# A change to a kernel

A Trainium2 kernel in raw Bass. Each change is traced through the code before it is run; then its result is given, and at the end why.

## The inputs

The reference program's inputs, by name, type and shape:

~~~text
L0_attn_x: float32 [2, 2048, 256]
L0_attn_qkv_w: float32 [768, 256]
L0_attn_qkv_b: float32 [768]
L0_attn_out_w: float32 [256, 256]
L0_attn_out_b: float32 [256]
L0_ffn_router_w0: float32 [256, 32]
L0_ffn_wg0: float32 [32, 256, 128]
L0_ffn_wu0: float32 [32, 256, 128]
L0_ffn_wd0: float32 [32, 128, 256]
L0_ffn_router_w1: float32 [256, 32]
L0_ffn_wg1: float32 [32, 256, 128]
L0_ffn_wu1: float32 [32, 256, 128]
L0_ffn_wd1: float32 [32, 128, 256]
L1_attn_Wq: float32 [256, 256]
L1_attn_Wk: float32 [256, 256]
L1_attn_Wv: float32 [256, 256]
L1_attn_Wb: float32 [256, 16]
L1_attn_Wg: float32 [256, 16]
L1_attn_Wo: float32 [256, 256]
L1_attn_bo: float32 [256]
L1_attn_ln1_g: float32 [256]
L1_attn_ln1_b: float32 [256]
L1_attn_ln2_g: float32 [256]
L1_attn_ln2_b: float32 [256]
L1_attn_w1: float32 [256, 1024]
L1_attn_b1: float32 [1024]
L1_attn_w2: float32 [1024, 256]
L1_attn_b2: float32 [256]
L1_ffn_norm_g: float32 [256]
L1_ffn_norm_b: float32 [256]
L1_ffn_slot_g: float32 [256]
L1_ffn_slot_b: float32 [256]
L1_ffn_scale: float32 [1]
L1_ffn_slot_embeds: float32 [16, 64, 256]
L1_ffn_Wg: float32 [16, 256, 512]
L1_ffn_bg: float32 [16, 512]
L1_ffn_Wu: float32 [16, 256, 512]
L1_ffn_bu: float32 [16, 512]
L1_ffn_Wd: float32 [16, 512, 256]
L1_ffn_bd: float32 [16, 256]
~~~

## The kernel

This version passes the check below. Parts that the changes do not touch are left out, as marked.

~~~python
from contextlib import ExitStack
import numpy as np
import concourse.bass as bass
from concourse import mybir
F32 = mybir.dt.float32
BF16 = mybir.dt.bfloat16
I32 = mybir.dt.int32
U32 = mybir.dt.uint32
ALU = mybir.AluOpType
ACT = mybir.ActivationFunctionType
X = mybir.AxisListType.X
P = 128
D = 256
KD = D // P
B = 2
S = 2048
T = B * S
NT = T // P
ST = S // P
H = 16
HD = D // H
EPS = 1e-5
class Steps:
    def __init__(self, sem, per=1, ahead=2):
        self.sem, self.per, self.ahead = sem, per, ahead
    def prime(self, eng):
        eng.sem_inc(self.sem, self.per * self.ahead)
    def at(self, t, j=None):
        return t * self.per + (self.ahead * self.per + (self.per if j is None else j))
    def before(self, t, back=None):
        back = self.ahead if back is None else back
        return t * self.per + (self.ahead - back + 1) * self.per
class Transfers:
    def __init__(self, sems, per=1, soft=False):
        self.sems, self.per, self.primed, self.ring = sems, per, 0 if soft else 32, len(sems)
    def prime(self, eng):
        for s in self.sems:
            eng.sem_inc(s, 32 * self.per)
    def at(self, t, p):
        step = 32 // self.ring
        return t * (step * self.per) + (self.primed + 32 - step * p) * self.per
# ... lines 42 to 45 left out
    def before(self, t, p):
        step = 32 // self.ring
        return t * (step * self.per) + (32 - step * p) * self.per
def hold(eng, gate):
    eng.sem_inc(gate, 1)
# ... lines 51 to 65 left out
class Semaphores:
# ... lines 67 to 72 left out
    def take(self, name, soft=False):
        if soft:
            return self.lasting.enter_context(self.nc.semaphore(name))
# ... lines 76 to 80 left out
            def _(sp):
                for sem in self.taken:
                    sp.sem_clear(sem)
        self.ctx.close()
        self.taken = []
class Phase:
    def __init__(self, nc, name, sems):
        self.nc, self.name, self.sems, self.ctx = nc, name, sems, ExitStack()
# ... lines 89 to 93 left out
    def sb(self, name, shape, dt=F32):
        return self.ctx.enter_context(self.nc.sbuf_tensor(f"{self.name}_{name}", shape, dt))
    def ps(self, name, shape, dt=F32):
        return self.ctx.enter_context(self.nc.psum_tensor(f"{self.name}_{name}", shape, dt))
    def sem(self, name, soft=False):
        return self.sems.take(f"{self.name}_{name}", soft)
    def steps(self, name, per=1, ahead=2):
        return Steps(self.sem(name), per, ahead)
    def transfers(self, name, per=1, soft=False, ring=2):
        return Transfers([self.sem(f"{name}{p}", soft) for p in range(ring)], per, soft)
# ... lines 104 to 111 left out
        def _(pool):
            pool.memset(ident[:, :], 0.0).then_inc(zeroed, 1)
            pool.wait_ge(zeroed, 1)
            pool.affine_select(out=ident[:, :], in_=ident[:, :], compare_op=ALU.not_equal, fill=1.0,
                               base=0, pattern=[[-1, P]], channel_multiplier=1).then_inc(made, 1)
            pool.wait_ge(made, 1)
GT = 4
GP = GT * P
# ... lines 120 to 166 left out
        gate = ph.sem("gate")
# ... lines 168 to 181 left out
        block = ph.block()
        @block.sync
        def _(sp):
            x_landed.prime(sp)
            sp.dma_start(w_in[:, :, :], qkv_w.rearrange("(c p) d -> p c d", p=P)).then_inc(w_in_landed, 16)
            sp.dma_start(bias[:, :], row_broadcast(qkv_b)).then_inc(consts_in, 16)
            sp.dma_start(rope_sb[:, :, :, :], rope).then_inc(consts_in, 16)
            def load(t, p):
                sp.wait_ge(norm.sem, norm.before(t))
                hold(sp, gate)
                sp.dma_start(x_in[:, p, :, :], x[bass.ds(t * GP, GP), :].rearrange("(n q) c -> q n c", q=P)).then_inc(x_landed.sems[p], 32)
            staged(sp, N, load)
# ... lines 194 to 289 left out
def phase_attention(nc, sems, qk_sb, v_sb, o_sb, ident, ident_bf, zeros, slots_x, slots_y, zeroed):
    PARTS = 3
    PAIRS = 6 * HD
# ... lines 293 to 306 stand in the diff
    UI = ITEMS // CH
    QI = UI // GS
    LEAD = 6
    with Phase(nc, "att", sems) as ph:
        k_stack = ph.sb("k_stack", [P, 2, ST, ROWS], BF16)
        q_stack = ph.sb("q_stack", [P, 2, ST, PAIRS], BF16)
# ... lines 313 to 319 stand in the diff
        sums = ph.sb("sums", [P, NT, H])
        maxes = ph.sb("maxes", [P, 2, ST, CH])
# ... lines 322 to 329 stand in the diff
        set_up = ph.sem("set_up")
# ... lines 331 to 333 left out
        gate = ph.sem("gate")
        turned = ph.steps("turned", KINDS)
        kept = ph.steps("kept", KINDS)
        max_scores = ph.steps("max_scores", ITEMS)
        reduced = ph.steps("reduced", ITEMS)
        max_found = ph.steps("max_found", CH)
# ... lines 340 to 347 stand in the diff
        o_summed = ph.steps("o_summed", CH)
        o_out = ph.steps("o_out", 2 * CH)
        divided = ph.sem("divided")
        block = ph.block()
        def heads(step):
# ... lines 353 to 357 left out
            def rounds(eng):
# ... lines 359 to 362 left out
                    head(h * 2 + 1, h, 1, 2)
# ... lines 364 to 369 stand in the diff
            return (n, p, c + 1) if c + 1 < CH else (n + 1, 1 - p, 0)
        def item(n, p, j, q):
            i = QI * (j + LEAD) + q
            return (n, p, i) if i < ITEMS else (n + 1, 1 - p, i - ITEMS)
        @block.sync
        def _(sp):
            zero_slots(nc, sp, zeros, slots_x, slots_y, zeroed)
            sp.wait_ge(zeroed, 16 * ZEROINGS)
# ... lines 378 to 470 left out
        def _(pe):
# ... lines 472 to 498 left out
            def first_pass(n, p, i):
                tile, c = divmod(i, CH)
                if i == 0:
# ... lines 502 to 530 stand in the diff
                c, g = divmod(j, GS)
                def seek(q):
# ... lines 533 to 542 stand in the diff
                    turn_output(*previous(n, c))
# ... lines 544 to 551 left out
                if g == 3 and (c + 1 < CH or left >= 1):
# ... lines 553 to 565 stand in the diff
                turn_keys(0, 0, g)
# ... lines 567 to 576 left out
        def _(act):
# ... lines 578 to 590 left out
            def keep_output(n, chunk):
                act.wait_ge(pv.sem, pv.at(n, (chunk + 1) * GS))
                act.wait_ge(o_turned.sem, o_turned.at(n, chunk))
                nc.scalar.copy(o_t[:, :], ps_o[:, :]).then_inc(o_kept.sem, 1)
# ... lines 595 to 605 stand in the diff
# ... lines 606 to 622 left out
        def _(v):
# ... lines 624 to 627 left out
            v.memset(k_stack[:, 1, :, PAIRS:ROWS], 1.0).then_inc(set_up, 1)
            v.memset(v_h[:, :, :, HD:VW], 0.0).then_inc(set_up, 1)
            v.wait_ge(set_up, 3)
            v.memset(v_h[:, :, :, HD:HD + 1], 1.0).then_inc(set_up, 1)
# ... lines 632 to 638 stand in the diff
                v.wait_ge(reduced.sem, reduced.at(n, (c + 1) * UI))
                v.wait_ge(max_split.sem, max_split.at(n, 4 * (c - 1)))
                v.tensor_reduce(neg_max[:, c % 2, :], maxes[:, p, c * WT:(c + 1) * WT, :], X, ALU.max,
                                negate=True).then_inc(max_found.sem, 1)
# ... lines 643 to 691 left out
        ps_x = [ph.ps(f"ps_x{k}", [P, GP]) for k in range(KD)]
        ps_y = ph.ps("ps_y", [P, GT, D])
        ps_l = [ph.ps(f"ps_l{i}", [P, GT, 2 * GE]) for i in range(2)]
        gate = ph.sem("gate")
# ... lines 696 to 713 left out
        block = ph.block()
# ... lines 715 to 843 left out
        before = ph.sb("before", [P, NT + 1, GE], BF16)
# ... lines 845 to 865 left out
        block = ph.block()
# ... lines 867 to 957 left out
        def _(act):
            act.wait_ge(step, n["shifted"])
            nc.scalar.activation(work[:, :, :, :], work[:, :, :, :], ACT.Exp).then_inc(exped, 1)
            nc.scalar.activation(gap[:, :, :, :], gap[:, :, :, :], ACT.Exp).then_inc(exped, 1)
# ... lines 962 to 992 left out
    rows = slots_x.shape[0]
# ... lines 994 to 1019 left out
        gate = ph.sem("gate")
# ... lines 1021 to 1031 left out
        stored = ph.transfers("stored")
        block = ph.block()
# ... lines 1034 to 1058 left out
        def _(pool):
            if g == 0:
                for to in range(G):
                    scatter_tokens(pool, to, xn_sb, pos, slots_x, scattered[to])
                pool.wait_ge(scattered[G - 1], 16 * SCATTERS)
# ... lines 1064 to 1113 left out
        def _(v):
            for s in (h_ready, h_t_ready):
                s.prime(v)
            def multiply(t, p):
                v.wait_ge(silu.sem, silu.at(t))
                v.tensor_tensor(h[:, p % 2, :], gs[:, p % 2, :], ps_g[p % 2][:, HID:2 * HID], ALU.mult).then_inc(h_ready.sem, 1)
            def keep_h(t, p):
                v.wait_ge(h_turned.sem, h_turned.at(t))
                v.tensor_copy(h_t[:, p % 2, :], ps_h[p % 2][:, 0:P]).then_inc(h_t_ready.sem, 1)
            staged(v, N, multiply, keep_h, unroll=2 * GT)
PW = 3 * D + 2 * H
# ... lines 1125 to 1154 left out
        gate = ph.sem("gate")
# ... lines 1156 to 1176 left out
        stored = ph.transfers("stored")
        block = ph.block()
# ... lines 1179 to 1338 left out
CL = 16
NC = T // CL
NCB = S // CL
# ... lines 1342 to 1348 stand in the diff
        qk_in = ph.sb("qk_in", [P, 2, 2 * D])
        k_t = ph.sb("k_t", [P, 2, KD, P])
# ... lines 1351 to 1356 stand in the diff
        set_up = ph.sem("set_up")
        landed = ph.transfers("landed")
        turned = ph.steps("turned")
        kept = ph.steps("kept", 3)
        grams = ph.steps("grams", 2)
# ... lines 1362 to 1367 stand in the diff
        @block.sync
# ... lines 1369 to 1374 stand in the diff
                sp.dma_start(qk_in[:, p, :], proj[bass.ds(t * P, P), 0:2 * D]).then_inc(landed.sems[p], 32)
            def store(t, p):
                sp.wait_ge(selected.sem, selected.at(t))
# ... lines 1378 to 1385 stand in the diff
                s.prime(pe)
            def turn(t, p):
                pe.wait_ge(landed.sems[p], landed.at(t, p))
# ... lines 1389 to 1423 left out
        def _(v):
# ... lines 1425 to 1431 left out
            def select(t, p):
                v.wait_ge(stored.sems[p], stored.before(t, p))
                for pair in range(2):
                    got = ps_g[pair][:, :, 0:256].rearrange("q r (x i) -> q r x i", i=32)
# ... lines 1436 to 1438 left out
                    for i in range(2):
                        v.scalar_tensor_tensor(out[:, p, pair, i], got[:, i, :, CL:2 * CL], halves[:, 1:2], tmp[:, pair, i],
                                               ALU.mult, ALU.add).then_inc(selected.sem, 1)
# ... lines 1442 to 1472 stand in the diff
            return x[r // 2 * S:(r // 2 + 1) * S]
        @block.sync
# ... lines 1475 to 1498 stand in the diff
                    load(r + 1)
# ... lines 1500 to 1564 stand in the diff
                v.memset(t_t[:, :, t, :, t], 1.0).then_inc(t_clear, 1)
# ... lines 1566 to 1581 stand in the diff
    with Phase(nc, "mix", sems) as ph:
        pr = ph.sb("pr", [P, LOADS, PW])
        tp_in = ph.sb("tp_in", [P, LOADS, 2 * H, CL])
        fac_in = ph.sb("fac_in", [P, LOADS, 2, H])
        ends = ph.sb("ends", [P, B, H])
        ends_wide = ph.sb("ends_wide", [P, B, H, HD])
        b_gam = ph.sb("b_gam", [P, 2, H])
# ... lines 1589 to 1596 stand in the diff
        ps_e = ph.ps("ps_e", [P, GP])
        gate = ph.sem("gate")
# ... lines 1599 to 1602 left out
        landed = ph.transfers("landed", 3, ring=LOADS)
        wide_t = ph.steps("wide_t", 2, LOADS)
        wide_p = ph.steps("wide_p", 2, LOADS)
        kv_scaled = ph.steps("kv_scaled", 3, LOADS)
# ... lines 1607 to 1617 stand in the diff
# ... lines 1618 to 1621 left out
        def _(sp):
# ... lines 1623 to 1626 left out
            def load(t, p):
# ... lines 1628 to 1635 left out
                sp.dma_start(pr[:, p, :], proj[bass.ds(t * P, P), :]).then_inc(landed.sems[p], 32)
                sp.dma_start(tp_in[:, p].rearrange("q x t -> q (x t)"),
                             t_p[bass.ds(t * P, P)].rearrange("n a r x -> n (a r x)")).then_inc(landed.sems[p], 32)
# ... lines 1639 to 1654 stand in the diff
            qk_scaled.prime(pool)
            pool.wait_ge(ends_in, 16)
            pool.tensor_copy(ends_wide[:, :, :, :], ends[:, :, :].unsqueeze(3).to_broadcast([P, B, H, HD])).then_inc(ends_wid, 1)
            def wide_of(x):
                return x.unsqueeze(2).to_broadcast([P, H, HD])
            def third(p, i):
                return pr[:, p, i * D:(i + 1) * D].rearrange("q (h d) -> q h d", h=H)
            def scale_kv(t, p):
                beta = pr[:, p, 3 * D:3 * D + H]
# ... lines 1664 to 1670 left out
                pool.tensor_tensor(k_v[:, p % 2, :, 0, :], third(p, 1), wide_of(b_gam[:, p % 2, :]), ALU.mult).then_inc(kv_scaled.sem, 1)
            def scale_qk(t, p):
# ... lines 1673 to 1681 stand in the diff
            for s in (firsts, seconds, turned):
                s.prime(pe)
            pe.wait_ge(ends_wid, 1)
            for i in range(B):
                for half in range(KD):
                    c = (i * KD + half) * P
                    mm = pe.transpose(ps_e[:, c:c + P], ends_wide[:, i, half * HALF:(half + 1) * HALF, :].rearrange("q h d -> q (h d)"), ident[:, :])
            mm.then_inc(ends_turned, 1)
            def first(t, p):
# ... lines 1691 to 1696 stand in the diff
                        own = slice(32 * r, 32 * r + 32)
                        mm = pe.matmul(ps_x[p % 2][own, 32 * h:32 * h + 32], wide[own, p % 2, place(h), :, :].rearrange("q a t -> q (a t)"),
                                       k_v[own, p % 2, h, :, :].rearrange("q a d -> q (a d)"), start=True, stop=True, skip_group_check=True)
                mm.then_inc(firsts.sem, 1)
            def second(t, p):
# ... lines 1702 to 1705 left out
                for h in range(H):
                    for r in range(4):
                        own = slice(32 * r, 32 * r + 32)
                        mm = pe.matmul(ps_y[p % 2][own, 32 * h:32 * h + 32], wide[own, p % 2, H + place(h), :, :].rearrange("q a t -> q (a t)"),
# ... lines 1710 to 1719 stand in the diff
            staged(pe, NT, first, second, turn)
        @block.scalar
        def _(act):
# ... lines 1723 to 1727 left out
            def widen_t(t, p):
                act.wait_ge(landed.sems[p], landed.at(t, p))
                act.wait_ge(firsts.sem, firsts.before(t))
                widen(p, slice(0, H), wide_t)
            def keep_x(t, p):
# ... lines 1733 to 1739 stand in the diff
# ... lines 1740 to 1750 left out
# ... lines 1751 to 1765 stand in the diff
    SETS = B * KD
    with Phase(nc, "chain", sems) as ph:
# ... lines 1768 to 1777 left out
        gate = ph.sem("gate")
        cleared = ph.sem("cleared")
# ... lines 1780 to 1787 left out
        stored = ph.transfers("stored", SETS)
        block = ph.block()
# ... lines 1790 to 1792 left out
        def _(sp):
# ... lines 1794 to 1796 left out
            def load(t, p):
# ... lines 1798 to 1800 left out
                for s in range(SETS):
                    b, half = divmod(s, KD)
                    sp.dma_start(k_in[32 * s:32 * s + CL, p, :, :],
                                 k_end.rearrange("(n t) x -> n t x", t=CL)[bass.ds(t * CB + b * NCB, CB)][:, :, half * P:(half + 1) * P].rearrange("n t x -> t n x")).then_inc(k_landed.sems[p], 32)
            def store(t, p):
# ... lines 1806 to 1808 left out
                for s in range(SETS):
                    b, half = divmod(s, KD)
# ... lines 1811 to 1917 left out
        rows = ph.sb("rows", [P, 4, D])
# ... lines 1919 to 1938 left out
        gate = ph.sem("gate")
# ... lines 1940 to 1964 left out
        block = ph.block()
# ... lines 1966 to 2136 left out
        rows = ph.sb("rows", [P, 2, D])
# ... lines 2138 to 2144 left out
        ps = [ph.ps(f"ps{i}", [P, KD, GP]) for i in range(2)]
        ps_b = ph.ps("ps_b", [P, P])
        gate = ph.sem("gate")
# ... lines 2148 to 2157 left out
        block = ph.block()
        HALVES = JT // GT
        @block.sync
        def _(sp):
            sp.dma_start(se[:, :, :, :].rearrange("q a n c -> q (a n) c"),
                         slot_embeds.rearrange("e s d -> (e s) d").rearrange("(n p) c -> p n c", p=P)).then_inc(consts_in, 16)
            sp.dma_start(rows[:, 0, :], row_broadcast(slot_g)).then_inc(consts_in, 16)
            sp.dma_start(rows[:, 1, :], row_broadcast(slot_b)).then_inc(consts_in, 16)
            sp.dma_start(scale_col[:, :], row_broadcast(scale)).then_inc(consts_in, 16)
            for i, vec in enumerate((bg, bu)):
                sp.dma_start(bias_rows[i * SE * FT:(i + 1) * SE * FT, :], vec.rearrange("e (f p) -> (e f) p", p=P)).then_inc(consts_in, 16)
        @block.scalar
        def _(act):
            fetched.prime(act)
            def fetch(t, p):
                act.wait_ge(turned.sem, turned.before(t))
                hold(act, gate)
                nc.scalar.copy(flat(xs[:, p]), flat(xf_sb[:, bass.ds(t * GT, GT), :])).then_inc(fetched.sem, 1)
            staged(act, N, fetch)
# ... lines 2177 to 2244 left out
        ps = [ph.ps(f"ps{i}", [P, GP]) for i in range(TB)]
        ps_r = [ph.ps(f"ps_r{i}", [P, GP]) for i in range(2)]
        gate = ph.sem("gate")
# ... lines 2248 to 2251 left out
        sums = ph.steps("sums")
# ... lines 2253 to 2256 left out
        stored = ph.transfers("stored", TB)
        block = ph.block()
# ... lines 2259 to 2264 left out
        def _(sp):
            stored.prime(sp)
            def store(t, p, b):
                for i in range(TB):
                    sp.wait_ge(kept.sem, kept.at(t, i + 1))
                    hold(sp, gate)
                    sp.dma_start(logits_t[b * TB + i, bass.ds(t - b * JT, 1), :, :].rearrange("a q c -> q (a c)"),
                                 logit[:, p, i, :]).then_inc(stored.sems[p], 32)
            per_sequence(sp, store)
# ... lines 2274 to 2357 left out
        ps_s = ph.ps("ps_s", [P, KD, NS])
        gate = ph.sem("gate")
# ... lines 2360 to 2365 left out
        sums = ph.steps("sums")
# ... lines 2367 to 2369 left out
        block = ph.block()
# ... lines 2371 to 2451 left out
RING = 4
def load_soft_expert(sp, t, p, buffers, weights, landed):
    for dst, src in zip(buffers, weights):
# ... lines 2455 to 2467 left out
        gate = ph.sem("gate")
# ... lines 2469 to 2475 left out
        block = ph.block()
# ... lines 2477 to 2489 left out
        def _(pool):
            fetched.prime(pool)
            def fetch(t, p):
                pool.wait_ge(hiddens.sem, hiddens.before(t))
                hold(pool, gate)
                pool.tensor_copy(cols[:, p, :, :], bias_cols[:, :, bass.ds(t, 1), :].rearrange("q i a f -> q i (a f)")).then_inc(fetched.sem, 1)
            staged(pool, SE, fetch)
# ... lines 2497 to 2565 left out
        gate = ph.sem("gate")
# ... lines 2567 to 2574 left out
        stored = ph.transfers("stored")
        block = ph.block()
# ... lines 2577 to 2594 left out
        def _(pool):
            widened.prime(pool)
            def widen(t, p):
                pool.wait_ge(spread.sem, spread.before(t))
                hold(pool, gate)
                pool.tensor_copy(wide[:, p, :, :], token_neg_max[:, bass.ds(t * GT, GT)].unsqueeze(2).to_broadcast([P, GT, P])).then_inc(widened.sem, 1)
            staged(pool, N, widen)
# ... lines 2602 to 2657 left out
def two_layers(nc, t, out):
    scratch = {}
    for name, shape in (("slots_x", [G * (SLOTS + P), D]), ("slots_y", [G * (SLOTS + P), D]), ("proj", [T, PW]),
                        ("gram", [T, 2 * H * CL]), ("t_p", [T, 2, 2, LW]), ("factors", [T, 2, H]),
                        ("u_o", [T, 2, D]), ("k_end", [T, D]), ("delta_out", [T, D]), ("logits_t", [NT // GT, JT, P, GP])):
        scratch[name] = nc.dram_tensor(name, shape, F32, kind="Internal").ap()
    slots_x, slots_y, proj, gram, t_p, factors, u_o, k_end, delta_out, logits_t = scratch.values()
# ... lines 2665 to 2668 left out
    with ExitStack() as sems, ExitStack() as whole:
        def held(ctx, name, shape, dt=F32):
            return ctx.enter_context(nc.sbuf_tensor(name, shape, dt))
# ... lines 2672 to 2674 left out
        ident = held(whole, "ident", [P, P])
        ident_bf = held(whole, "ident_bf", [P, P], BF16)
        layer = sems.enter_context(Semaphores(nc, sems))
# ... lines 2678 to 2687 left out
                def _(v):
                    v.tensor_copy(ident_bf[:, :], ident[:, :]).then_inc(set_up, 1)
                    v.memset(zeros[:, :], 0.0).then_inc(set_up, 1)
                    v.wait_ge(set_up, 2)
# ... lines 2692 to 2701 left out
                def _(sp):
                    load_gate_up(sp, w_gu, *experts[0][:2], w_landed[0])
# ... lines 2704 to 2714 left out
        phase_combine(nc, layer, x_sb, z_sb, weight, pos, slots_y, attn1("Wq", "Wk", "Wv"), attn1("Wb", "Wg"),
                      *attn1("ln1_g", "ln1_b"), proj, ident)
# ... lines 2717 to 2724 stand in the diff
            layer.clear()
            phase_chain(nc, layer, w_q, gam_col, halves, u_o, k_end, delta_out, ident)
# ... lines 2727 to 2736 left out
        with ExitStack() as ctx:
# ... lines 2738 to 2740 left out
            landed = Transfers([layer.take(f"soft_landed{p}") for p in range(RING)], 3, soft=True)
            with nc.Block() as block:
                @block.sync
                def _(sp):
                    for e in range(RING):
                        load_soft_expert(sp, e, e, buffers, weights, landed)
# ... lines 2747 to 2771 left out
~~~

## The check

Each version is built for the chip and then run in the instruction-level simulator with its race detector on. The run must end, and the outputs must be finite and agree with the reference within bounds. A version can fail by a data race, a semaphore race, a deadlock, NaN or inf, wrong values, a read of memory that it has not written, or a refusal by the build. The simulator fills memory that was never written with NaN and refuses most reads of bytes that still belong to an earlier tile. The race detector takes semaphore waits and drains, with what follows from them, as order. Queue order serves between TensorE's matmuls and transposes, except in the row-tile case below; on another engine it does not order a compute instruction's write after an earlier compute instruction's read, whatever the distance. It also counts as data races, when nothing orders them, two engines on one PSUM bank and 32-partition quadrant, reads included; two matmuls from different row tiles of one tiling mode into one bank and quadrant; and two Pool instructions in which different Q7 cores both read or both write the same 16 partitions, the cores being counted from each operand's start partition. A wait on an engine's compute instruction covers its earlier compute instructions. Most reads of SBUF or PSUM bytes last written under another tensor's name are refused, padding included.

## Change 1, to the kernel above

~~~diff
--- before.py
+++ after.py
@@ -293,14 +293,14 @@
     ROWS = PAIRS + PARTS
     W = 512
     CH = S // W
-    NH = 2
+    BANKS = 3
     GK = 4
     VW = 32
     STEPS = S // W * (ST // GK)
     GS = ST // GK
     WT = W // P
     TG = 1024 // P
-    RING = 4
+    RING = 2
     SCALE = float(HD) ** -0.5
     KINDS = 4
     ITEMS = ST * CH
@@ -313,7 +313,7 @@
         rest = ph.sb("rest", [P, 2, ST, HD])
         k_t = ph.sb("k_t", [P, 2, S], BF16)
         q_t = ph.sb("q_t", [P, 2, S], BF16)
-        prob = ph.sb("prob", [P, RING, 2, W])
+        prob = ph.sb("prob", [P, RING * GK, W])
         v_h = ph.sb("v_h", [P, 2, ST, VW])
         o_t = ph.sb("o_t", [P, W])
         o_sum = ph.sb("o_sum", [P, 2, WT, HD + 1])
@@ -322,8 +322,8 @@
         neg_max = ph.sb("neg_max", [P, 2, WT])
         max_rest = ph.sb("max_rest", [P, 2, WT])
         max_parts = ph.sb("max_parts", [P, 2, WT, 4], BF16)
-        ps_m = [ph.ps(f"ps_m{i}", [P, W]) for i in range(2)]
-        ps_s = [ph.ps(f"ps_s{i}", [P, 2 * W]) for i in range(NH)]
+        ps_m = [ph.ps(f"ps_m{i}", [P, W]) for i in range(BANKS)]
+        ps_s = [ph.ps(f"ps_s{i}", [P, W]) for i in range(BANKS)]
         ps_o = ph.ps("ps_o", [P, W])
         ps_tro = ph.ps("ps_tr", [P, W])
         ps_tr = ps_tro[:, :].bitcast(BF16)
@@ -340,8 +340,8 @@
         max_split = ph.steps("max_split", 4 * CH)
         max_turned = ph.steps("max_turned", CH)
         max_kept = ph.steps("max_kept", CH)
-        scores = ph.steps("scores", STEPS * NH)
-        expd = ph.steps("expd", STEPS * NH)
+        scores = ph.steps("scores", ITEMS)
+        expd = ph.steps("expd", ITEMS)
         pv = ph.steps("pv", STEPS)
         o_kept = ph.steps("o_kept", CH)
         o_turned = ph.steps("o_turned", CH)
@@ -364,6 +364,13 @@
                 head(2 * H - 2, H - 1, 0, 1)
                 head(2 * H - 1, H - 1, 1, 0)
             return rounds
+        def bank(p, i):
+            return (i + p) % BANKS
+        def freed(p, i):
+            before = i - BANKS
+            if before < 0:
+                before = max(k for k in range(ITEMS - BANKS, ITEMS) if bank(1 - p, k) == bank(p, i)) - ITEMS
+            return before + 1
         def previous(n, c):
             return (n, c - 1) if c else (n - 1, CH - 1)
         def following(n, p, c):
@@ -502,29 +509,28 @@
                     pe.wait_ge(kept.sem, kept.at(n, 3))
                 if i == ITEMS // 2:
                     pe.wait_ge(kept.sem, kept.at(n, 4))
-                pe.wait_ge(reduced.sem, reduced.at(n, i - 1))
-                pe.matmul(ps_m[i % 2][:, :], q_t[0:PAIRS, p, tile * P:(tile + 1) * P],
+                pe.wait_ge(reduced.sem, reduced.at(n, freed(p, i)))
+                pe.matmul(ps_m[bank(p, i)][:, :], q_t[0:PAIRS, p, tile * P:(tile + 1) * P],
                           k_t[0:PAIRS, p, c * W:(c + 1) * W], start=True, stop=True).then_inc(max_scores.sem, 1)
-            def score(n, p, j, half):
+            def score(n, p, j, q):
                 chunk, group = divmod(j, GS)
-                if group == 0 and half == 0:
+                i = j * GK + q
+                if group == 0 and q == 0:
                     pe.wait_ge(max_kept.sem, max_kept.at(n, chunk + 1))
-                pe.wait_ge(expd.sem, expd.at(n, j * NH + half - NH + 1))
-                for i in range(2):
-                    tile = group * GK + half * 2 + i
-                    mm = pe.matmul(ps_s[half][:, i * W:(i + 1) * W], k_t[0:ROWS, p, tile * P:(tile + 1) * P],
-                                   q_t[0:ROWS, p, chunk * W:(chunk + 1) * W], start=True, stop=True)
-                mm.then_inc(scores.sem, 1)
+                pe.wait_ge(expd.sem, expd.at(n, freed(p, i)))
+                tile = group * GK + q
+                pe.matmul(ps_s[bank(p, i)][:, :], k_t[0:ROWS, p, tile * P:(tile + 1) * P],
+                          q_t[0:ROWS, p, chunk * W:(chunk + 1) * W], start=True, stop=True).then_inc(scores.sem, 1)
             def against_v(n, p, j):
                 chunk, group = divmod(j, GS)
                 if j == 0:
                     pe.wait_ge(v_copied.sem, v_copied.at(n))
                 if group == 0:
                     pe.wait_ge(o_kept.sem, o_kept.at(n, chunk))
-                pe.wait_ge(expd.sem, expd.at(n, j * NH + NH))
+                pe.wait_ge(expd.sem, expd.at(n, (j + 1) * GK))
                 for i in range(GK):
                     mm = pe.matmul(ps_o[i * VW:(i + 1) * VW, :], v_h[:, p, group * GK + i, :],
-                                   prob[:, (j * NH + i // 2) % RING, i % 2, :],
+                                   prob[:, (j * GK + i) % (RING * GK), :],
                                    start=(group == 0), stop=(group == GS - 1), skip_group_check=True)
                 mm.then_inc(pv.sem, 1)
             def step(n, h, p, j, left, first):
@@ -533,10 +539,11 @@
                     m, pm, i = item(n, p, j, q)
                     if left >= (1 if j + LEAD >= STEPS else 0):
                         first_pass(m, pm, i)
-                for half in range(NH):
+                for q in range(GK):
                     if left >= 0:
-                        score(n, p, j, half)
-                    seek(half)
+                        score(n, p, j, q)
+                    if q < QI - 1:
+                        seek(q)
                 if g == 1 and not (first and c == 0):
                     if left >= 0:
                         pe.wait_ge(max_kept.sem, max_kept.at(n, c + 1))
@@ -553,13 +560,12 @@
                     if left >= 1 and (c + 1 < CH or left >= 2):
                         pe.wait_ge(kept.sem, kept.at(n + 1, c + 2))
                     turn_max(*following(n, p, c))
-                seek(2)
                 if j:
                     if left >= 0:
                         against_v(n, p, j - 1)
                 elif not first:
                     against_v(n - 1, 1 - p, STEPS - 1)
-                seek(3)
+                seek(QI - 1)
             turn_queries(0, 0, 0)
             for g in range(2):
                 pe.wait_ge(kept.sem, kept.at(0, g + 1))
@@ -595,11 +601,10 @@
             def step(n, h, p, j, left, first):
                 c, g = divmod(j, GS)
                 if left >= 0:
-                    for half in range(NH):
-                        i = j * NH + half
+                    for i in range(j * GK, (j + 1) * GK):
                         act.wait_ge(scores.sem, scores.at(n, i + 1))
-                        act.wait_ge(pv.sem, pv.at(n, j - RING // NH + 1))
-                        nc.scalar.activation(prob[:, i % RING, :, :].rearrange("q a w -> q (a w)"), ps_s[half][:, :],
+                        act.wait_ge(pv.sem, pv.at(n, j - RING + 1))
+                        nc.scalar.activation(prob[:, i % (RING * GK), :], ps_s[bank(p, i)][:, :],
                                              ACT.Exp, scale=SCALE).then_inc(expd.sem, 1)
                 if g == 0 and not (first and c == 0):
                     keep_output(*previous(n, c))
@@ -632,7 +637,7 @@
             def reduce(n, p, i):
                 tile, c = divmod(i, CH)
                 v.wait_ge(max_scores.sem, max_scores.at(n, i + 1))
-                v.tensor_reduce(maxes[:, p, tile, c:c + 1], ps_m[i % 2][:, :], X, ALU.max).then_inc(reduced.sem, 1)
+                v.tensor_reduce(maxes[:, p, tile, c:c + 1], ps_m[bank(p, i)][:, :], X, ALU.max).then_inc(reduced.sem, 1)
                 if i % UI == UI - 1:
                     find_max(n, p, i // UI)
             def find_max(n, p, c):
@@ -1342,7 +1347,7 @@
 HR = H // 2
 LW = HR * CL
 CPT = P // CL
-def phase_gram(nc, sems, proj, gram, halves, ident):
+def phase_gram(nc, sems, proj, gram, factors, decay, gains, halves, ident):
     HC = P // 32
     with Phase(nc, "gram", sems) as ph:
         by_block = ph.sb("by_block", [P, CPT])
@@ -1351,6 +1356,11 @@
         rhs = ph.sb("rhs", [P, 2, 2 * KD, HC, 2, 32])
         tmp = ph.sb("tmp", [P, 2, 2, 8, CL])
         out = ph.sb("out", [P, 2, 2, 2, 8, CL])
+        bg = ph.sb("bg", [P, B, CL, 2 * H])
+        beta = ph.sb("beta", [P, 2, HR, CL])
+        g = ph.sb("g", [P, 2, HR, CL])
+        gam = ph.sb("gam", [P, HR, CL])
+        fac = ph.sb("fac", [P, B, CL, 2, H])
         ps_t = [ph.ps(f"ps_t{i}", [P, 2 * KD, P]) for i in range(2)]
         ps_g = [ph.ps(f"ps_g{i}", [P, 2, GP]) for i in range(2)]
         gate = ph.sem("gate")
@@ -1362,6 +1372,13 @@
         halved = ph.steps("halved", 2)
         selected = ph.steps("selected", 4)
         stored = ph.transfers("stored")
+        bg_in = ph.sem("bg_in")
+        cleared = ph.sem("cleared")
+        gates = ph.steps("gates", 4)
+        decays = ph.steps("decays", 2 * (CL - 1))
+        decayed = ph.steps("decayed", 2)
+        facs = ph.steps("facs", 4)
+        fac_out = ph.sem("fac_out")
         block = ph.block()
         def idle(t, p):
             pass
@@ -1369,6 +1386,8 @@
         def _(sp):
             for s in (landed, stored):
                 s.prime(sp)
+            for b in range(B):
+                sp.dma_start(bg[:, b, :, :], proj[b * S:(b + 1) * S, 3 * D:PW].rearrange("(n t) c -> n t c", t=CL)).then_inc(bg_in, 16)
             def load(t, p):
                 sp.wait_ge(turned.sem, turned.before(t))
                 hold(sp, gate)
@@ -1378,8 +1397,57 @@
                 hold(sp, gate)
                 sp.dma_start(gram[bass.ds(t * P, P), :], out[:, p].rearrange("q a b x i -> q (a b x i)")).then_inc(stored.sems[p], 32)
             staged(sp, NT, load, idle, store)
+            for b in range(B):
+                sp.wait_ge(facs.sem, facs.at(2 * b + 1))
+                sp.dma_start(factors[b * S:(b + 1) * S].rearrange("(n t) a h -> n (t a h)", t=CL),
+                             fac[:, b].rearrange("q t a h -> q (t a h)")).then_inc(fac_out, 16)
             for t in (NT - 2, NT - 1):
                 sp.wait_ge(stored.sems[t % 2], stored.at(t, t % 2))
+            sp.wait_ge(fac_out, 16 * B)
+        @block.gpsimd
+        def _(pool):
+            for s in (gates, decays, decayed, facs):
+                s.prime(pool)
+            pool.memset(decay[:, :, :, :, :], 0.0).then_inc(cleared, 1)
+            pool.memset(gains[:, :, :, :, :], 0.0).then_inc(cleared, 1)
+            pool.wait_ge(cleared, 2)
+            for t in range(CL):
+                pool.memset(decay[:, :, t, :, t], 1.0).then_inc(cleared, 1)
+                pool.memset(gains[:, :, t, :, t], 1.0).then_inc(cleared, 1)
+            pool.wait_ge(bg_in, 16 * B)
+            pool.wait_ge(cleared, 2 + 2 * CL)
+            for r in range(2 * B):
+                b, p = divmod(r, 2)
+                pool.wait_ge(decayed.sem, decayed.before(r))
+                for i in range(2):
+                    own = slice(4 * i, 4 * i + 4)
+                    pool.tensor_copy(g[:, p, own, :].rearrange("q (f e) t -> q f e t", f=2),
+                                     by_head(bg[:, b, :, H:2 * H], p, i)).then_inc(gates.sem, 1)
+                    pool.tensor_copy(beta[:, p, own, :].rearrange("q (f e) t -> q f e t", f=2),
+                                     by_head(bg[:, b, :, 0:H], p, i)).then_inc(gates.sem, 1)
+                pool.wait_ge(gates.sem, gates.at(r))
+                for t in range(1, CL):
+                    if t > 1:
+                        pool.wait_ge(decays.sem, decays.at(r, 2 * (t - 1)))
+                    pool.tensor_tensor(decay[:, r, 0:t, :, t], decay[:, r, 0:t, :, t - 1],
+                                       g[:, p, :, t].unsqueeze(1).to_broadcast([P, t, HR]), ALU.mult).then_inc(decays.sem, 1)
+                    pool.tensor_tensor(gains[:, r, t, :, 0:t], gains[:, r, t - 1, :, 0:t],
+                                       g[:, p, :, t].unsqueeze(2).to_broadcast([P, HR, t]), ALU.mult).then_inc(decays.sem, 1)
+                pool.wait_ge(decays.sem, decays.at(r))
+                pool.wait_ge(facs.sem, facs.before(r, 1))
+                pool.tensor_tensor(gam[:, :, :], decay[:, r, 0, :, :], g[:, p, :, 0:1].to_broadcast([P, HR, CL]),
+                                   ALU.mult).then_inc(decayed.sem, 1)
+                pool.tensor_tensor(gains[:, r, :, :, :], gains[:, r, :, :, :],
+                                   beta[:, p, :, :].rearrange("q h t -> q t h").unsqueeze(3).to_broadcast([P, CL, HR, CL]),
+                                   ALU.mult).then_inc(decayed.sem, 1)
+                pool.wait_ge(decayed.sem, decayed.at(r))
+                for i in range(2):
+                    own = slice(4 * i, 4 * i + 4)
+                    pool.tensor_copy(by_head(fac[:, b, :, 0, :], p, i),
+                                     gam[:, own, :].rearrange("q (f e) t -> q f e t", f=2)).then_inc(facs.sem, 1)
+                    pool.tensor_copy(by_head(fac[:, b, :, 1, :], p, i),
+                                     decay[:, r, :, own, CL - 1].rearrange("q t (f e) -> q f e t", f=2)).then_inc(facs.sem, 1)
+            pool.wait_ge(facs.sem, facs.at(2 * B - 1))
         @block.tensor
         def _(pe):
             for s in (turned, grams):
@@ -1442,31 +1510,16 @@
             staged(v, NT, select)
 def by_head(x, pair, i):
     return x.rearrange("q t (f r s e) -> q t f r s e", f=2, r=2, s=2)[:, :, :, pair, i, :].rearrange("q t f e -> q f e t")
-def phase_lanes(nc, sems, proj, gram, t_p, factors):
+def phase_lanes(nc, sems, gram, decay, gains, t_p):
     ROUNDS = 2 * B
     with Phase(nc, "lanes", sems) as ph:
-        bg = ph.sb("bg", [P, B, CL, 2 * H])
         g_in = ph.sb("g_in", [P, 2, CL, 2, 2, LW // 2])
-        neg_b = ph.sb("neg_b", [P, 2, HR, CL])
-        g = ph.sb("g", [P, 2, HR, CL])
-        decay = ph.sb("decay", [P, 2, CL, HR, CL])
-        gam = ph.sb("gam", [P, 2, HR, CL])
-        a_neg = ph.sb("a_neg", [P, 2, CL, HR, CL])
         prod = ph.sb("prod", [P, (CL - 1) * HR * (CL - 1)])
         t_t = ph.sb("t_t", [P, 2, CL, HR, CL])
-        p_t = ph.sb("p_t", [P, 2, CL, HR, CL])
-        fac = ph.sb("fac", [P, B, CL, 2, H])
-        bg_in = ph.sem("bg_in")
-        decay_clear = ph.sem("decay_clear")
         t_clear = ph.sem("t_clear")
         landed = ph.transfers("landed")
-        gates = ph.steps("gates", 4)
-        decays = ph.steps("decays", CL)
-        a_negs = ph.steps("a_negs", 2)
-        p_ts = ph.steps("p_ts")
+        sums = ph.steps("sums", 2)
         t_ts = ph.steps("t_ts", 2 * (CL - 1))
-        facs = ph.steps("facs", 4)
-        fac_out = ph.sem("fac_out")
         stored = ph.transfers("stored", 2)
         block = ph.block()
         def rows(x, r):
@@ -1475,24 +1528,18 @@
         def _(sp):
             for s in (landed, stored):
                 s.prime(sp)
-            for b in range(B):
-                sp.dma_start(bg[:, b, :, :], proj[b * S:(b + 1) * S, 3 * D:PW].rearrange("(n t) c -> n t c", t=CL)).then_inc(bg_in, 16)
             def load(r):
                 p = r % 2
-                sp.wait_ge(p_ts.sem, p_ts.before(r))
+                sp.wait_ge(sums.sem, sums.before(r))
                 sp.dma_start(g_in[:, p].rearrange("q t r a x -> q t (r a x)"),
                              rows(gram, r).rearrange("(n t) c -> n t c", t=CL)[:, :, p * 2 * LW:(p + 1) * 2 * LW]).then_inc(landed.sems[p], 32)
             def store(r):
                 p = r % 2
                 dst = rows(t_p, r).rearrange("(n t) a r x -> n t a r x", t=CL)
-                sp.wait_ge(p_ts.sem, p_ts.at(r))
-                sp.dma_start(dst[:, :, 1, p, :], p_t[:, p].rearrange("q j h t -> q j (h t)")).then_inc(stored.sems[p], 32)
+                sp.wait_ge(sums.sem, sums.at(r))
+                sp.dma_start(dst[:, :, 1, p, :], decay[:, r].rearrange("q j h t -> q j (h t)")).then_inc(stored.sems[p], 32)
                 sp.wait_ge(t_ts.sem, t_ts.at(r))
                 sp.dma_start(dst[:, :, 0, p, :], t_t[:, p].rearrange("q j h t -> q j (h t)")).then_inc(stored.sems[p], 32)
-                if p:
-                    sp.wait_ge(facs.sem, facs.at(r))
-                    sp.dma_start(rows(factors, r).rearrange("(n t) a h -> n (t a h)", t=CL),
-                                 fac[:, r // 2].rearrange("q t a h -> q (t a h)")).then_inc(fac_out, 16)
             load(0)
             for r in range(ROUNDS):
                 if r + 1 < ROUNDS:
@@ -1500,65 +1547,10 @@
                 store(r)
             for r in (ROUNDS - 2, ROUNDS - 1):
                 sp.wait_ge(stored.sems[r % 2], stored.at(r, r % 2))
-            sp.wait_ge(fac_out, 16 * B)
-        @block.scalar
-        def _(act):
-            for s in (gates, facs):
-                s.prime(act)
-            act.wait_ge(bg_in, 16 * B)
-            for r in range(ROUNDS):
-                b, p = divmod(r, 2)
-                act.wait_ge(decays.sem, decays.before(r))
-                act.wait_ge(a_negs.sem, a_negs.before(r))
-                for i in range(2):
-                    own = slice(4 * i, 4 * i + 4)
-                    nc.scalar.copy(g[:, p, own, :].rearrange("q (f e) t -> q f e t", f=2),
-                                   by_head(bg[:, b, :, H:2 * H], p, i)).then_inc(gates.sem, 1)
-                    nc.scalar.mul(neg_b[:, p, own, :].rearrange("q (f e) t -> q f e t", f=2),
-                                  by_head(bg[:, b, :, 0:H], p, i), -1.0).then_inc(gates.sem, 1)
-                act.wait_ge(decays.sem, decays.at(r))
-                for i in range(2):
-                    own = slice(4 * i, 4 * i + 4)
-                    nc.scalar.copy(by_head(fac[:, b, :, 0, :], p, i),
-                                   gam[:, p, own, :].rearrange("q (f e) t -> q f e t", f=2)).then_inc(facs.sem, 1)
-                    nc.scalar.copy(by_head(fac[:, b, :, 1, :], p, i),
-                                   decay[:, p, :, own, CL - 1].rearrange("q t (f e) -> q f e t", f=2)).then_inc(facs.sem, 1)
-        @block.gpsimd
-        def _(pool):
-            for s in (decays, a_negs, p_ts):
-                s.prime(pool)
-            pool.memset(decay[:, :, :, :, :], 0.0).then_inc(decay_clear, 1)
-            pool.wait_ge(decay_clear, 1)
-            for t in range(CL):
-                pool.memset(decay[:, :, t, :, t], 1.0).then_inc(decay_clear, 1)
-            pool.wait_ge(decay_clear, 1 + CL)
-            for r in range(ROUNDS):
-                p = r % 2
-                pool.wait_ge(gates.sem, gates.at(r))
-                pool.wait_ge(facs.sem, facs.before(r))
-                for t in range(1, CL):
-                    if t > 1:
-                        pool.wait_ge(decays.sem, decays.at(r, t - 1))
-                    pool.tensor_tensor(decay[:, p, 0:t, :, t], decay[:, p, 0:t, :, t - 1],
-                                       g[:, p, :, t].unsqueeze(1).to_broadcast([P, t, HR]), ALU.mult).then_inc(decays.sem, 1)
-                pool.wait_ge(decays.sem, decays.at(r, CL - 1))
-                pool.tensor_tensor(gam[:, p, :, :], decay[:, p, 0, :, :], g[:, p, :, 0:1].to_broadcast([P, HR, CL]),
-                                   ALU.mult).then_inc(decays.sem, 1)
-                two = decay[:, p].rearrange("q j (r h) t -> q j r (h t)", r=2)
-                pool.wait_ge(landed.sems[p], landed.at(r, p))
-                pool.wait_ge(t_ts.sem, t_ts.before(r))
-                pool.tensor_tensor(a_neg[:, p].rearrange("q j (r h) t -> q j r (h t)", r=2), g_in[:, p, :, :, 0, :], two,
-                                   ALU.mult).then_inc(a_negs.sem, 1)
-                pool.wait_ge(a_negs.sem, a_negs.at(r, 1))
-                flat_a = a_neg[:, p].rearrange("q j h t -> q j (h t)")
-                pool.tensor_tensor(flat_a, flat_a, neg_b[:, p].rearrange("q h t -> q (h t)").unsqueeze(1).to_broadcast([P, CL, LW]),
-                                   ALU.mult).then_inc(a_negs.sem, 1)
-                pool.wait_ge(stored.sems[p], stored.before(r, p))
-                pool.tensor_tensor(p_t[:, p].rearrange("q j (r h) t -> q j r (h t)", r=2), g_in[:, p, :, :, 1, :], two,
-                                   ALU.mult).then_inc(p_ts.sem, 1)
         @block.vector
         def _(v):
             t_ts.prime(v)
+            sums.prime(v)
             v.memset(t_t[:, :, :, :, :], 0.0).then_inc(t_clear, 1)
             v.wait_ge(t_clear, 1)
             for t in range(CL):
@@ -1566,16 +1558,19 @@
             v.wait_ge(t_clear, 1 + CL)
             for r in range(ROUNDS):
                 p = r % 2
-                v.wait_ge(a_negs.sem, a_negs.at(r))
+                v.wait_ge(landed.sems[p], landed.at(r, p))
+                for a, scale in ((0, gains), (1, decay)):
+                    two = scale[:, r].rearrange("q j (r h) t -> q j r (h t)", r=2)
+                    v.tensor_tensor(two, g_in[:, p, :, :, a, :], two, ALU.mult).then_inc(sums.sem, 1)
                 v.wait_ge(stored.sems[p], stored.before(r, p))
+                v.wait_ge(sums.sem, sums.at(r))
                 for t in range(1, CL):
                     v.wait_ge(t_ts.sem, t_ts.at(r, 2 * (t - 1)))
                     terms = prod[:, 0:t * HR * t].rearrange("q (i h j) -> q i h j", i=t, h=HR)
-                    v.tensor_tensor(terms, t_t[:, p, 0:t, :, 0:t],
-                                    a_neg[:, p, 0:t, :, t].rearrange("q j h -> q h j").unsqueeze(1).to_broadcast([P, t, HR, t]),
+                    v.tensor_tensor(terms, t_t[:, p, 0:t, :, 0:t], gains[:, r, t, :, 0:t].unsqueeze(1).to_broadcast([P, t, HR, t]),
                                     ALU.mult).then_inc(t_ts.sem, 1)
                     v.wait_ge(t_ts.sem, t_ts.at(r, 2 * t - 1))
-                    v.tensor_reduce(t_t[:, p, 0:t, :, t], terms, X, ALU.add).then_inc(t_ts.sem, 1)
+                    v.tensor_reduce(t_t[:, p, 0:t, :, t], terms, X, ALU.add, negate=True).then_inc(t_ts.sem, 1)
 def phase_mix(nc, sems, proj, t_p, factors, halves, w_q, gam_col, u_o, k_end, ident):
     LOADS = 4
     HALF = H // 2
@@ -1589,8 +1584,9 @@
         wide = ph.sb("wide", [P, 2, 2 * H, 2, CL])
         k_v = ph.sb("k_v", [P, 2, H, 2, HD])
         q_gam = ph.sb("q_gam", [P, 2, H, HD])
-        k_out = ph.sb("k_out", [P, 2, H, HD])
-        nat = ph.sb("nat", [P, 2, 4, H, HD])
+        k_out = ph.sb("k_out", [P, LOADS, H, HD])
+        nat = ph.sb("nat", [P, 2, 3, H, HD])
+        u_y = ph.sb("u_y", [P, LOADS, 2, H, HD])
         ps_x = [ph.ps(f"ps_x{i}", [P, GP]) for i in range(2)]
         ps_y = [ph.ps(f"ps_y{i}", [P, GP]) for i in range(2)]
         ps_t = [ph.ps(f"ps_t{i}", [P, GP]) for i in range(2)]
@@ -1607,11 +1603,12 @@
         qk_scaled = ph.steps("qk_scaled", 2, LOADS)
         firsts = ph.steps("firsts")
         x_kept = ph.steps("x_kept", 2)
+        u_kept = ph.steps("u_kept")
         seconds = ph.steps("seconds")
         y_kept = ph.steps("y_kept", 2)
         turned = ph.steps("turned")
         w_q_kept = ph.steps("w_q_kept", KD)
-        stored = ph.transfers("stored", 2)
+        stored = ph.transfers("stored", 2, ring=LOADS)
         block = ph.block()
         def idle(t, p):
             pass
@@ -1639,16 +1636,18 @@
                 sp.dma_start(fac_in[:, p].rearrange("q a h -> q (a h)"),
                              factors[bass.ds(t * P, P)].rearrange("n a h -> n (a h)")).then_inc(landed.sems[p], 32)
             def store(t, p):
+                sp.wait_ge(u_kept.sem, u_kept.at(t))
+                hold(sp, gate)
                 sp.wait_ge(y_kept.sem, y_kept.at(t))
                 hold(sp, gate)
                 sp.dma_start(u_o[bass.ds(t * P, P)].rearrange("n a x -> n (a x)"),
-                             nat[:, p % 2, 1:3].rearrange("q a h d -> q (a h d)")).then_inc(stored.sems[p % 2], 32)
+                             u_y[:, p].rearrange("q a h d -> q (a h d)")).then_inc(stored.sems[p], 32)
                 sp.wait_ge(qk_scaled.sem, qk_scaled.at(t))
                 hold(sp, gate)
-                sp.dma_start(k_end[bass.ds(t * P, P), :], k_out[:, p % 2].rearrange("q h d -> q (h d)")).then_inc(stored.sems[p % 2], 32)
+                sp.dma_start(k_end[bass.ds(t * P, P), :], k_out[:, p].rearrange("q h d -> q (h d)")).then_inc(stored.sems[p], 32)
             staged(sp, NT, load, idle, idle, idle, idle, store, unroll=LOADS)
-            for t in (NT - 2, NT - 1):
-                sp.wait_ge(stored.sems[t % 2], stored.at(t, t % 2))
+            for t in range(NT - LOADS, NT):
+                sp.wait_ge(stored.sems[t % LOADS], stored.at(t, t % LOADS))
         @block.gpsimd
         def _(pool):
             kv_scaled.prime(pool)
@@ -1673,9 +1672,9 @@
                 pool.wait_ge(y_kept.sem, y_kept.before(t))
                 hold(pool, gate)
                 pool.tensor_tensor(q_gam[:, p % 2, :, :], third(p, 0), wide_of(fac_in[:, p, 0, :]), ALU.mult).then_inc(qk_scaled.sem, 1)
-                pool.wait_ge(stored.sems[p % 2], stored.before(t, p % 2))
-                hold(pool, gate)
-                pool.tensor_tensor(k_out[:, p % 2, :, :], third(p, 1), wide_of(fac_in[:, p, 1, :]), ALU.mult).then_inc(qk_scaled.sem, 1)
+                pool.wait_ge(stored.sems[p], stored.before(t, p))
+                hold(pool, gate)
+                pool.tensor_tensor(k_out[:, p, :, :], third(p, 1), wide_of(fac_in[:, p, 1, :]), ALU.mult).then_inc(qk_scaled.sem, 1)
             staged(pool, NT, scale_kv, scale_qk, unroll=LOADS)
         @block.tensor
         def _(pe):
@@ -1691,6 +1690,7 @@
                 pe.wait_ge(wide_t.sem, wide_t.at(t))
                 pe.wait_ge(kv_scaled.sem, kv_scaled.at(t))
                 pe.wait_ge(x_kept.sem, x_kept.before(t))
+                pe.wait_ge(u_kept.sem, u_kept.before(t))
                 hold(pe, gate)
                 for h in range(H):
                     for r in range(4):
@@ -1710,10 +1710,10 @@
                                        nat[own, p, 0:2, h, :], start=True, stop=True, skip_group_check=True)
                 mm.then_inc(seconds.sem, 1)
             def turn(t, p):
-                pe.wait_ge(y_kept.sem, y_kept.at(t))
+                pe.wait_ge(y_kept.sem, y_kept.at(t, 1))
                 pe.wait_ge(w_q_kept.sem, w_q_kept.before(t))
                 for half in range(KD):
-                    for i, a in enumerate((0, 3)):
+                    for i, a in enumerate((0, 2)):
                         c = (half * 2 + i) * P
                         mm = pe.transpose(ps_t[p % 2][:, c:c + P], nat[:, p, a, half * HALF:(half + 1) * HALF, :].rearrange("q h d -> q (h d)"), ident[:, :])
                 mm.then_inc(turned.sem, 1)
@@ -1733,7 +1733,6 @@
                 act.wait_ge(seconds.sem, seconds.before(t))
                 widen(p, slice(H, 2 * H), wide_p)
                 act.wait_ge(firsts.sem, firsts.at(t))
-                act.wait_ge(stored.sems[p % 2], stored.before(t, p % 2))
                 act.wait_ge(turned.sem, turned.before(t))
                 for a in range(2):
                     nc.scalar.copy(nat[:, p % 2, a, :, :], ps_x[p % 2].rearrange("q (h a d) -> q h a d", a=2, d=HD)[:, :, a, :]).then_inc(x_kept.sem, 1)
@@ -1751,15 +1750,19 @@
         @block.vector
         def _(v):
             y_kept.prime(v)
+            u_kept.prime(v)
+            def keep_u(t, p):
+                v.wait_ge(firsts.sem, firsts.at(t))
+                v.wait_ge(stored.sems[p], stored.before(t, p))
+                v.tensor_copy(u_y[:, p, 0, :, :], ps_x[p % 2].rearrange("q (h a d) -> q h a d", a=2, d=HD)[:, :, 1, :]).then_inc(u_kept.sem, 1)
             def keep_y(t, p):
                 got = ps_y[p % 2].rearrange("q (h a d) -> q h a d", a=2, d=HD)
                 v.wait_ge(seconds.sem, seconds.at(t))
                 v.wait_ge(qk_scaled.sem, qk_scaled.at(t, 1))
-                v.wait_ge(stored.sems[p], stored.before(t, p))
                 v.wait_ge(turned.sem, turned.before(t))
-                v.tensor_tensor(nat[:, p, 3, :, :], got[:, :, 0, :], q_gam[:, p % 2, :, :], ALU.subtract).then_inc(y_kept.sem, 1)
-                v.tensor_copy(nat[:, p, 2, :, :], got[:, :, 1, :]).then_inc(y_kept.sem, 1)
-            staged(v, NT, keep_y)
+                v.tensor_tensor(nat[:, p % 2, 2, :, :], got[:, :, 0, :], q_gam[:, p % 2, :, :], ALU.subtract).then_inc(y_kept.sem, 1)
+                v.tensor_copy(u_y[:, p, 1, :, :], got[:, :, 1, :]).then_inc(y_kept.sem, 1)
+            staged(v, NT, keep_u, keep_y, unroll=LOADS)
 CB = 4
 def phase_chain(nc, sems, w_q, gam_col, halves, u_o, k_end, o_dram, ident):
     N = NCB // CB
@@ -2717,8 +2720,11 @@
         layer.clear()
         with ExitStack() as ctx:
             halves = held(ctx, "halves", [P, 2])
-            phase_gram(nc, layer, proj, gram, halves, ident)
-            phase_lanes(nc, layer, proj, gram, t_p, factors)
+            with ExitStack() as lanes:
+                decay = held(lanes, "decay", [P, 2 * B, CL, HR, CL])
+                gains = held(lanes, "gains", [P, 2 * B, CL, HR, CL])
+                phase_gram(nc, layer, proj, gram, factors, decay, gains, halves, ident)
+                phase_lanes(nc, layer, gram, decay, gains, t_p)
             w_q = held(ctx, "w_q", [P, KD, NC, 2, CL])
             gam_col = held(ctx, "gam_col", [P, KD, NC])
             phase_mix(nc, layer, proj, t_p, factors, halves, w_q, gam_col, u_o, k_end, ident)
~~~

### Trace

1. The diff, in order.
   - Attention constants: `NH` goes, `BANKS = 3` comes, `RING` is 2. `prob` becomes `[P, 8, W]`.
   - Attention PSUM: `ps_m` and `ps_s` become three `[P, W]` tiles each. `scores` and `expd` count `ITEMS`.
   - `bank` and `freed` are added. `first_pass`, `score`, ACT's `step` and `reduce` use one or both; `against_v` and PE's `step` change too.
   - `phase_gram`: new `bg`, `beta`, `g`, `gam`, `fac`, seven semaphores, SP loads and stores, and a Pool block that fills `decay` and `gains`.
   - `phase_lanes`: the ACT and Pool blocks go. Vector scales `gains` and `decay` in place, with new `sums`, and the reduce gets `negate=True`.
   - `phase_mix`: `k_out` has 4 slots, `nat` 3 planes, `u_y` and `u_kept` are new, `stored` has ring 4. Vector gets `keep_u` and ACT's `keep_x` loses its `stored` wait.
   - Caller: `decay` and `gains` are held over gram and lanes.

2. Attention banks. `ps_m` 3, `ps_s` 3, `ps_o` 1 and `ps_tr` 1 make 8, and each `[P, 512]` fp32 tile is 2 KiB, one bank. The total fits.

3. Does `freed` name the last user of the bank? ITEMS = 16*4 = 64.
   - p=0, i=0 uses bank 0. The previous head (p=1) has items 61, 62, 63 in banks 2, 0, 1, so k=62 and `freed` = -1. `expd.at(n, -1)` covers item 62.
   - i=1: k=63, value 0. i=2: k=61, value -2.
   - p=1, i=0 uses bank 1. Previous items 61, 62, 63 are in banks 1, 2, 0, so k=61 and the value is -2.
   - i=3 gives 1, which is item 0. i=63 gives 61, which is item 60.
   - For n=0 the prime of 128 meets 127. Closed by `before + 1`.

4. Can the scores deadlock? Score q=3 of step j now waits for the exp of item 4j. That exp waits for score 4j and `pv.at(n, j - 1)`, which is `against_v(j-2)`, issued in PE step j-1. `keep_output` in ACT step j waits for `against_v(j-1)`, issued in PE step j after its scores. These close. ACT's other work in lines 606 to 622 is left out and cannot be judged.

5. `prob` slots: step j writes slots 4(j%2) to 4(j%2)+3, last read by `against_v(j-2)`, which the `pv` wait covers. The reader takes `(j * GK + i) % 8` after `expd.at(n, (j + 1) * GK)`. 64 % 8 = 0, so heads join cleanly.

6. Gram, Pool block.
   - Zeroing is waited with 2, the diagonals with 2 + 32.
   - `decays` has 30 per round. Round 0 is primed to 60; t=2 waits for 62, t=15 for 88, and the end for 90.
   - `decay[j,h,t]` comes from t-1, and `gains[t,h,j]` from row t-1, whose element j=t-1 is the 1.0 of the diagonal.
   - Reuse of `g[p]` and `beta[p]`: `decayed.before(r)` = 2r+2 = `at(r-2)`.
   - Reuse of `gam`: `facs.before(r, 1)` = 4r+8 = `at(r-1)`.
   - Every operand is SBUF, starts at partition 0 and has at most three free dimensions. The Trainium skill's GPSIMD page asks for a semaphore wait where a Pool instruction reads what other cores wrote; here every read after a write has one.
   - `fac` leaves after `facs.at(2 * b + 1)`, when both pairs are done. `fac_out` ends at 32, which is waited. Closed.

7. Lanes.
   - Is `gains` in (t, h, j) order compatible with `g_in` plane 0, previously paired with (j, h, t)? Plane 0 fed the triangular system T, so it should be the key-key product, symmetric in j and t. The lines that form it are left out, but the roles agree.
   - Beta is indexed by t in both versions. The sign moves from `neg_b` to `negate=True`, which has the same result for a sum.
   - `load(r)` waits for `sums.before(r)` = 2r+2, round r-2. `t_t` reuse waits for `stored.before`. The in-place results are waited by `sums.at(r)`.
   - Bytes per partition: old 116,768, new 65,536 + 32,768 + 7,200 + 16,384 = 121,888. Growth is 5,120, and the full total cannot be formed.

8. Mix, ring of 4. For t = p+4k, `stored.at` = 16t + (64-8p)*2 = 64k+128. The sem holds 64 from the prime and gains 64 per use, so this matches. `before` = 64k+64. The last four tiles are waited. `u_y[:, p]` and `k_out[:, p]` are rewritten only after it.

9. Mix, `nat`. Plane 2 is written first in `keep_y`, so `turn` waiting for `y_kept.at(t, 1)` covers it. Its rewrite waits for `turned.before(t)`. ACT no longer needs `stored`, because the store reads `u_y`. Closed.

10. Mix, `ps_x`. The writer is `first(t)`, ending in `firsts`. Its reuse waits for `x_kept.before(t)` and `u_kept.before(t)` = t+1 = `at(t-2)`, so PE against both readers is ordered.
    Are the two readers ordered with each other?
    - ACT, `keep_x(t)`: `act.wait_ge(firsts.sem, firsts.at(t))`, `turned.before(t)`, then `nc.scalar.copy(nat[:, p % 2, a, :, :], ps_x[p % 2]...)` for a = 0, 1.
    - Vector, `keep_u(t)`: `firsts.at(t)`, `stored.before(t, p)`, then `v.tensor_copy(u_y[:, p, 0, :, :], ps_x[p % 2]...)`.
    Both read all 128 partitions of one 2 KiB bank. For t=0, `turned.before(0)` and `stored.before(0, 0)` are met by primes, so one increment of `firsts` releases both.

11. Does a longer chain order them? Vector would need `x_kept(t)`, which reaches it through `second(t)` and `seconds.at(t)`. That wait stands in `keep_y(t)`, after `keep_u(t)`. Its earlier `keep_y` calls give only `seconds` of older tiles. ACT would need `u_kept(t)`. Its printed waits are `seconds.before(t)`, `firsts.at(t)` and `turned.before(t)`, and `turned(t-2)` reaches Vector work only up to `keep_y(t-2)`'s first instruction, which comes before `keep_u(t)`. For t=5, ACT is known to be after `keep_y(3)`'s first instruction, not after `keep_u(5)`. Neither direction is ordered.

12. Does read against read matter? The Trainium skill's PSUM page says ScalarE and VectorE reading one bank and quadrant at once raise `PSUM_COLLISION`, even at different columns and with reads on both sides. The check counts two engines on one bank and quadrant as a data race, reads included. The old code had only ACT reading `ps_x`; its Vector function took `ps_y`. The pair is new.

13. Weighing. Attention, gram and lanes close on the printed lines, with a small remainder for ACT's hidden lines and for space. The pair on `ps_x` is unordered for every tile from the first one, whatever the schedule. The forecast is a PSUM bank conflict between `keep_x` and `keep_u` in the mix phase.

Verdict before the run: it fails with a data race (chance of passing: 5 in 100).

### Result

The version failed with a semaphore race.

~~~text
SemaphoreRace: DVE (I-12530) waits for semaphore $247 lanes_stored0 >= 128, which can be met by SP (I-12351) (incremented it to 96), SP (I-12353) (incremented it to 128) and also by SP (I-12353) (incremented it to 128), SP (I-12363) (incremented it to 160): on hardware the wait may pass after either.
~~~

## Trying a fix

DVE's wait for 128 is `stored.before(2, 0)`: prime 64 plus round 0's two stores. SP (I-12363), which reaches 160, fits round 2's store of `decay`. It needs only `sums.at(2)`, and change 1 placed both `sums` increments before DVE's `stored` wait; Pool's old `p_ts` increment followed its own. Round 2's increment is thus ordered after neither the wait nor round 0's completions, so it can replace part of (I-12353) while `t_t` is still being read. The `stored` wait must precede the `sums` increments; that also orders later rounds. Mix's `stored` waits are safe: `u_kept(t)` follows Vector's wait for the same older transfers. Steps 10 to 12 hold on a separate fault: `keep_x` and `keep_u` read one `ps_x` bank unordered. `keep_u` must wait for `x_kept.at(t)`, which keeps ACT free of `stored`.

~~~diff
--- before.py
+++ after.py
@@ -1560,8 +1560,8 @@
                 p = r % 2
                 v.wait_ge(landed.sems[p], landed.at(r, p))
+                v.wait_ge(stored.sems[p], stored.before(r, p))
                 for a, scale in ((0, gains), (1, decay)):
                     two = scale[:, r].rearrange("q j (r h) t -> q j r (h t)", r=2)
                     v.tensor_tensor(two, g_in[:, p, :, :, a, :], two, ALU.mult).then_inc(sums.sem, 1)
-                v.wait_ge(stored.sems[p], stored.before(r, p))
                 v.wait_ge(sums.sem, sums.at(r))
                 for t in range(1, CL):
@@ -1755,4 +1755,5 @@
                 v.wait_ge(firsts.sem, firsts.at(t))
                 v.wait_ge(stored.sems[p], stored.before(t, p))
+                v.wait_ge(x_kept.sem, x_kept.at(t))
                 v.tensor_copy(u_y[:, p, 0, :, :], ps_x[p % 2].rearrange("q (h a d) -> q h a d", a=2, d=HD)[:, :, 1, :]).then_inc(u_kept.sem, 1)
             def keep_y(t, p):
~~~

Round r's stores now follow the wait for round r-2, so no later increment can fill that count; SP can finish those older stores without the current round. In mix, Vector reads `ps_x` only after both ACT copies, and `first(t + 2)` still waits for both readers. The new wait adds a deadlock risk through left-out ACT lines and the stage order; ACT's printed waits reach back only to tile t-2. No count or tile size changes, but later faults may still be hidden. Chance of passing: 82 in 100.

The patched version passed the check.

The pass confirms that the two hunks together satisfy the check; neither was run alone, and the patched version was not run on a chip. No run reported the `ps_x` pair. The patch cures the race and gives up overlap: both products wait for round r-2's stores, and `keep_u` waits for ACT's copies. "`keep_u` must wait" is too strong: ACT could wait for `u_kept.at(t)`. "Reach back only to tile t-2" is false: `firsts.at(t)` names tile t.

## Why change 1 failed

For a wait for at least a count of DMA increments, an uncounted increment is safe only when it is ordered after the wait or after the increments that the wait counted. Before the change, Pool's `pool.wait_ge(stored.sems[p], stored.before(r, p))` stood ahead of the `p_t` product, and SP's first store waited for `p_ts`. A chip can meet this fault too: the Trainium skill's DMA page says that two DMAs in flight on one semaphore can fill each other's count.

The trace in hindsight. Step 7 went wrong. It relied on "`t_t` reuse waits for `stored.before`", taking a wait with the right value for a wait with one meaning. It did not check where that wait stands against the `sums` increments, nor which SP increments may already be pending there. Following the waits that left with the removed Pool block leads to the gap.

Step 13's closing of lanes is therefore false, and its forecast named a fault other than the one reported. The byte sums in step 7 recount correctly.

Steps 10 to 12 describe a second fault, the unordered ACT and Vector reads of one `ps_x` bank. By the printed waits and the check's rule it stands in the failing version, and the patched version orders the pair through `x_kept`. It lies in the mix phase, after lanes, and the message does not report it; the detector on that pair alone: not run.

To carry over. When a change removes an engine's block or moves its work, check for each wait on a DMA semaphore not only that its value is right, but also that every increment it does not count is still ordered after the wait or after the increments that it counts.
